# A change to a kernel

A Trainium2 kernel in raw Bass. Each change is traced through the code before it is run; then its result is given, and at the end why.

## The inputs

The reference program's inputs, by name, type and shape:

~~~text
r_item_his: int32 [512, 256]
r_seq_lens: int32 [512]
L0_rec_embedding: float32 [125000, 64]
L0_rec_gate_kernel: float32 [192, 256]
L0_rec_gate_bias: float32 [256]
L0_rec_cand_kernel: float32 [192, 128]
L0_rec_cand_bias: float32 [128]
~~~

## The kernel

This version passes the check below.

~~~python
import concourse.bass as bass
from concourse import mybir
from contextlib import ExitStack
F32 = mybir.dt.float32
F32R = mybir.dt.float32r
BF16 = mybir.dt.bfloat16
I32 = mybir.dt.int32
ALU = mybir.AluOpType
ACT = mybir.ActivationFunctionType
AX = mybir.AxisListType
P = 128
LANES = 2
HALF_STEPS = 2
QUAD_STEPS = 2 * HALF_STEPS
COLS = HALF_STEPS * LANES * P
HOLD = 2.0 ** 100
def gru_kernel(nc, item_his, seq_lens, embedding, gate_kernel, gate_bias, cand_kernel, cand_bias, out):
    B, T = item_his.shape
    N_ITEMS, D = embedding.shape
    H = cand_bias.shape[0]
    GROUPS = B // P
    assert GROUPS == 4 and H == P and 2 * D == P
    STEPS = 2 * T + 4 * QUAD_STEPS
    MASK_BLOCKS = -(-STEPS // P)
    REC = T + 2
    MAX_TURN = T // QUAD_STEPS + 1
    MAX_QUADS = MAX_TURN + T // QUAD_STEPS
    TURN_BITS = MAX_TURN.bit_length()
    QUAD_SHIFT = QUAD_STEPS.bit_length() - 1
    COPY_BITS = 4
    EARLY = 4 * HALF_STEPS
    assert EARLY <= 2 * QUAD_STEPS
    TURN_BLOCKS = -(-(MAX_QUADS + 2) // P)
    sorted_dram = nc.dram_tensor("sorted_dram", [B, REC], I32, kind="Internal").ap()
    ended_dram = nc.dram_tensor("ended_dram", [MASK_BLOCKS * P, LANES * P], BF16, kind="Internal").ap()
    turn_dram = nc.dram_tensor("turn_dram", [TURN_BLOCKS * P, LANES * P], I32, kind="Internal").ap()
    ctx = ExitStack()
    with ctx:
        def sb(name, shape, dt):
            return ctx.enter_context(nc.sbuf_tensor(name, shape, dt))
        def pb(name):
            return ctx.enter_context(nc.psum_tensor(name, [P, COLS], F32))
        def sem(name):
            return ctx.enter_context(nc.semaphore(name))
        len_row_i = sb("len_row_i", [P, B], I32)
        key_row = sb("key_row", [P, B], F32)
        number_row = sb("number_row", [P, B], F32)
        records = sb("records", [P, GROUPS, REC], I32)
        wrap = sb("wrap", [P, GROUPS, T], F32)
        number_col = sb("number_col", [P, GROUPS], F32)
        key_col = sb("key_col", [P, GROUPS], F32)
        above = sb("above", [P, GROUPS, B], F32)
        rank_f = sb("rank_f", [P, GROUPS], F32)
        ranked = sb("ranked", [P, GROUPS, REC], I32)
        items = sb("items", [P, LANES, STEPS], I32)
        shifted = sb("shifted", [P, LANES, STEPS], I32)
        early_items = sb("early_items", [P, LANES, EARLY], I32)
        turns_first = sb("turns_first", [P, LANES], I32)
        turn_col = sb("turn_col", [P, LANES], I32)
        turn_col_1 = sb("turn_col_1", [P, LANES], I32)
        turn_col_f = sb("turn_col_f", [P, LANES], F32)
        turn_bits = sb("turn_bits", [P, TURN_BITS, LANES], I32)
        before_turn = sb("before_turn", [P, LANES, T], I32)
        upper = sb("upper", [P, GROUPS], F32)
        place_f = sb("place_f", [P, GROUPS], F32)
        place_i = sb("place_i", [P, GROUPS], I32)
        to_place = sb("to_place", [P, GROUPS, B], BF16)
        len_wide = sb("len_wide", [P, GROUPS, P], BF16)
        early_f = sb("early_f", [P, GROUPS, EARLY + 1], F32)
        early_rest = sb("early_rest", [P, GROUPS, EARLY + 1], F32)
        early_part = sb("early_part", [P, GROUPS, 3, EARLY + 1], BF16)
        early_sum = sb("early_sum", [P, GROUPS, 3, EARLY + 1], F32)
        early = sb("early", [P, GROUPS, EARLY + 1], I32)
        mirror = sb("mirror", [P, GROUPS], F32)
        len_f = sb("len_f", [P, GROUPS], F32)
        ones = sb("ones", [P, P], F32)
        zeros = sb("zeros", [P, P], F32)
        ident = sb("ident", [P, P], F32)
        len_row = sb("len_row", [P, GROUPS, P], F32)
        len_up = sb("len_up", [P, GROUPS, P], I32)
        quad_row = sb("quad_row", [P, GROUPS, P], I32)
        turn_step = sb("turn_step", [P, LANES, P], F32)
        column_quads = sb("column_quads", [P, LANES, P], F32)
        most = sb("most", [P, 1], F32)
        counts = sb("counts", [P, 1 + LANES], I32)
        least = sb("least", [P, LANES], F32)
        second_end = sb("second_end", [P, LANES, P], F32)
        step_col = sb("step_col", [P, MASK_BLOCKS], F32)
        first_over = sb("first_over", [P, MASK_BLOCKS, LANES * P], F32)
        second_on = sb("second_on", [P, MASK_BLOCKS, LANES * P], F32)
        ended = sb("ended", [P, MASK_BLOCKS, LANES * P], BF16)
        turns = sb("turns", [P, TURN_BLOCKS, LANES * P], I32)
        w_x = sb("w_x", [P, 3 * H], F32)
        w_x_hi = sb("w_x_hi", [P, 3 * H], F32R)
        w_x_lo = sb("w_x_lo", [P, 3 * H], F32R)
        w_h = sb("w_h", [P, 3 * H], F32)
        bias_row = sb("bias_row", [1, 3 * H], F32)
        bias_rest = sb("bias_rest", [1, 2, 3 * H], F32)
        bias_part = sb("bias_part", [1, 4, 3 * H], BF16)
        bias_w = sb("bias_w", [4, 3 * H], BF16)
        turn_now = sb("turn_now", [P, LANES, P], I32)
        item_now = [sb(f"item_now{j}", [P, 4], I32) for j in range(2)]
        x_raw = [sb(f"x_raw{j}", [P, 4, D], F32) for j in range(2)]
        x_split = [sb(f"x_split{j}", [P, 4, 2, D], F32) for j in range(2)]
        x_parts = [sb(f"x_parts{j}", [P, COLS], F32R) for j in range(2)]
        aux = [sb(f"aux{j}", [4, COLS], BF16) for j in range(2)]
        h = [sb(f"h{l}", [P, P], F32) for l in range(LANES)]
        r_gate = [sb(f"r_gate{l}", [P, P], F32) for l in range(LANES)]
        u_gate = [sb(f"u_gate{l}", [P, P], F32) for l in range(LANES)]
        rh = [sb(f"rh{l}", [P, P], F32) for l in range(LANES)]
        fresh = [sb(f"fresh{l}", [P, P], F32) for l in range(LANES)]
        kept = [sb(f"kept{l}", [P, P], F32) for l in range(LANES)]
        cand = [sb(f"cand{l}", [P, P], F32) for l in range(LANES)]
        first_final = [sb(f"first_final{l}", [P, P], F32) for l in range(LANES)]
        final_rows = sb("final_rows", [P, GROUPS, H], F32)
        RC = [[pb(f"RC{l}{j}") for j in range(2)] for l in range(LANES)]
        U = [pb(f"U{l}") for l in range(LANES)]
        xT = [pb(f"xT{j}") for j in range(2)]
        s_in_len = sem("in_len")
        s_in_his = sem("in_his")
        s_in_w = sem("in_w")
        s_in_bias = sem("in_bias")
        s_bias_rows = sem("bias_rows")
        s_const = sem("const")
        s_pool = sem("pool_chain")
        s_dve = sem("dve_chain")
        s_w_hi = sem("w_x_hi_ready")
        s_w_lo = sem("w_x_lo_ready")
        s_ends = sem("ends_ready")
        s_cleared = sem("first_final_cleared")
        s_wrapped = sem("wrapped")
        s_bias_part = sem("bias_part_ready")
        s_bias_rest = sem("bias_rest_ready")
        s_scattered = sem("scattered")
        s_ranked = sem("ranked_landed")
        s_to_place = sem("to_place_ready")
        s_lens = sem("lens_spread")
        s_counts = sem("counts_ready")
        s_early_parts = sem("early_parts_ready")
        s_early = sem("early_items_ready")
        s_items = sem("items_ready")
        s_ended = sem("ended_ready")
        s_ended_out = sem("ended_stored")
        s_aux = sem("aux_ready")
        s_item_now = sem("item_now_ready")
        s_item_seen = sem("item_now_seen")
        s_x = [sem(f"x_landed{j}") for j in range(2)]
        s_end = [sem(f"ended_landed{j}") for j in range(2)]
        s_xT = sem("xT_ready")
        s_hi = sem("hi_ready")
        s_lo = sem("lo_ready")
        s_parts = sem("x_parts_ready")
        s_xu = sem("x_update_done")
        s_h = [sem(f"h_ready{l}") for l in range(LANES)]
        s_rpre = [sem(f"r_pre{l}") for l in range(LANES)]
        s_upre = [sem(f"u_pre{l}") for l in range(LANES)]
        s_cpre = [sem(f"c_pre{l}") for l in range(LANES)]
        s_r = [sem(f"r_gate{l}") for l in range(LANES)]
        s_u = [sem(f"u_gate{l}") for l in range(LANES)]
        s_c = [sem(f"c_ready{l}") for l in range(LANES)]
        s_rh = [sem(f"rh_ready{l}") for l in range(LANES)]
        s_kept = [sem(f"kept_ready{l}") for l in range(LANES)]
        s_fresh = [sem(f"fresh_ready{l}") for l in range(LANES)]
        s_zeroed = sem("turned_zeroed")
        s_turns = sem("turns_ready")
        s_turns_out = sem("turns_stored")
        s_turn = sem("turn_landed")
        s_turn_seen = sem("turn_seen")
        s_final = sem("final_transposed")
        s_rows = sem("first_rows_ready")
        s_rows_2 = sem("second_rows_ready")
        s_act = sem("act_table")
        s_out = sem("out_stored")
        s_loads_over = sem("loads_over")
        block = ctx.enter_context(nc.Block())
        def pair(lane):
            return slice(lane * HALF_STEPS * P, (lane + 1) * HALF_STEPS * P)
        def r_col(step):
            return slice(step * P, (step + 1) * P)
        def c_col(step):
            return r_col(HALF_STEPS + step)
        def quads(eng):
            eng.wait_ge(s_counts, 1)
            return eng.value_load(counts[0:1, 0:1], min_val=1, max_val=MAX_QUADS)
        def wrap_items(eng, link, g):
            his = records[:, g, 0:T]
            link(eng.tensor_scalar(wrap[:, g, :], his, 0.0, float(N_ITEMS), ALU.is_lt, ALU.mult))
            link(eng.tensor_tensor(wrap[:, g, :], wrap[:, g, :], his, ALU.add))
            return eng.tensor_scalar(his, wrap[:, g, :], 0.0, float(N_ITEMS - 1), ALU.max, ALU.min)
        @block.sync
        def _(sp):
            lens_1 = seq_lens.rearrange("(o b) -> o b", o=1)
            sp.dma_start(len_row_i[:, :], lens_1.to_broadcast([P, B])).then_inc(s_in_len, 16)
            sp.dma_start(records[:, :, T], seq_lens.rearrange("(p g) -> p g", g=GROUPS),
                         allow_slow_non_contiguous=True).then_inc(s_in_len, 16)
            sp.dma_start(records[:, :, 0:T], item_his.rearrange("(p g) t -> p g t", g=GROUPS)).then_inc(s_in_his, 16)
            for half in range(2):
                rows = slice(half * D, half * D + D)
                sp.dma_start(w_x[rows, 0:2 * H], gate_kernel[0:D, :]).then_inc(s_in_w, 16)
                sp.dma_start(w_x[rows, 2 * H:3 * H], cand_kernel[0:D, :]).then_inc(s_in_w, 16)
            sp.dma_start(w_h[:, 0:2 * H], gate_kernel[D:D + H, :]).then_inc(s_in_w, 16)
            sp.dma_start(w_h[:, 2 * H:3 * H], cand_kernel[D:D + H, :]).then_inc(s_in_w, 16)
            sp.dma_start(bias_row[:, 0:2 * H], gate_bias.rearrange("(o b) -> o b", o=1)).then_inc(s_in_bias, 16)
            sp.dma_start(bias_row[:, 2 * H:3 * H], cand_bias.rearrange("(o b) -> o b", o=1)).then_inc(s_in_bias, 16)
            sp.wait_ge(s_scattered, 16 * GROUPS)
            sp.dma_start(ranked[:, :, :], sorted_dram.rearrange("(g p) c -> p g c", p=P)).then_inc(s_ranked, 16)
            sp.wait_ge(s_bias_part, 3)
            sp.wait_ge(s_const, 7)
            for row in range(4):
                sp.dma_start(bias_w[row:row + 1, :], bias_part[0:1, row, :]).then_inc(s_bias_rows, 16)
            def store_ended(blk):
                sp.dma_start(ended_dram[blk * P:(blk + 1) * P, :], ended[:, blk, :]).then_inc(s_ended_out, 16)
            def store_turns(blk):
                sp.wait_ge(s_turns, blk + 1)
                sp.dma_start(turn_dram[blk * P:(blk + 1) * P, :], turns[:, blk, :]).then_inc(s_turns_out, 16)
            def load_turn(quad):
                row = turn_dram[bass.ds(quad, 1), :]
                sp.dma_start(turn_now[:, :, :].rearrange("p l b -> p (l b)"),
                             row.to_broadcast([P, LANES * P])).then_inc(s_turn, 16)
            def load_ended(j, first_step):
                rows = ended_dram[bass.ds(first_step, HALF_STEPS), :].rearrange("s (l b) -> l s b", l=LANES)
                sp.dma_start(aux[j][3:4, :].rearrange("o (l s b) -> o l s b", l=LANES, b=P),
                             rows.unsqueeze(0)).then_inc(s_end[j], 16)
            sp.wait_ge(s_ended, 1)
            store_ended(0)
            store_turns(0)
            sp.wait_ge(s_aux, 1)
            sp.wait_ge(s_ended_out, 16)
            load_ended(0, 0)
            load_ended(1, HALF_STEPS)
            sp.wait_ge(s_turns_out, 16)
            load_turn(1)
            for blk in range(1, TURN_BLOCKS):
                store_turns(blk)
            for blk in range(1, MASK_BLOCKS):
                sp.wait_ge(s_ended, blk + 1)
                store_ended(blk)
            n = quads(sp)
            sp.wait_ge(s_ended_out, 16 * MASK_BLOCKS)
            sp.wait_ge(s_turns_out, 16 * TURN_BLOCKS)
            with sp.Fori(0, n) as q:
                for j in range(2):
                    sp.wait_ge(s_xu, 2 * q + j + 1)
                    load_ended(j, q * QUAD_STEPS + QUAD_STEPS + j * HALF_STEPS)
                sp.wait_ge(s_zeroed, q + 1)
                load_turn(q + 2)
            sp.wait_ge(s_end[0], 16 * n + 16)
            sp.wait_ge(s_end[1], 16 * n + 16)
            sp.wait_ge(s_turn, 16 * n + 16)
            sp.sem_inc(s_loads_over, 1)
        @block.gpsimd
        def _(pool):
            nc.gpsimd.iota(number_row[:, :], pattern=[[1, B]], base=0, channel_multiplier=0,
                           allow_small_or_imprecise_dtypes=True).then_inc(s_const, 1)
            nc.gpsimd.iota(number_col[:, :], pattern=[[1, GROUPS]], base=0, channel_multiplier=GROUPS,
                           allow_small_or_imprecise_dtypes=True).then_inc(s_const, 1)
            nc.gpsimd.iota(records[:, :, T + 1], pattern=[[1, GROUPS]], base=0,
                           channel_multiplier=GROUPS).then_inc(s_const, 1)
            chain = [0]
            def link(ins):
                chain[0] += 1
                ins.then_inc(s_pool, 1)
                pool.wait_ge(s_pool, chain[0])
            link(nc.gpsimd.memset(ident[:, :], 0.0))
            nc.gpsimd.affine_select(out=ident[:, :], in_=ident[:, :], compare_op=ALU.not_equal, fill=1.0,
                                    base=0, pattern=[[-1, P]], channel_multiplier=1).then_inc(s_const, 1)
            nc.gpsimd.memset(zeros[:, :], 0.0)
            nc.gpsimd.memset(ones[:, :], 1.0).then_inc(s_const, 1)
            nc.gpsimd.iota(step_col[:, :], pattern=[[P, MASK_BLOCKS]], base=0, channel_multiplier=1,
                           allow_small_or_imprecise_dtypes=True).then_inc(s_const, 1)
            for j in range(2):
                last = nc.gpsimd.memset(aux[j][:, :], 1.0)
            last.then_inc(s_aux, 1)
            nc.gpsimd.memset(items[:, :, :].rearrange("p l s -> p (l s)"), 0)
            nc.gpsimd.memset(shifted[:, :, :].rearrange("p l s -> p (l s)"), 0).then_inc(s_const, 1)
            link(nc.gpsimd.memset(bias_part[0:1, 3, :], 0.0))
            link(nc.gpsimd.memset(bias_part[0:1, 3, H:2 * H], HOLD))
            for l in range(LANES):
                last = nc.gpsimd.memset(first_final[l][:, :], 0.0)
            last.then_inc(s_cleared, 1)
            nc.gpsimd.memset(h[0][:, :], 0.0).then_inc(s_h[0], 1)
            nc.gpsimd.memset(kept[1][:, :], 0.0)
            nc.gpsimd.memset(u_gate[1][:, :], 1.0)
            nc.gpsimd.memset(cand[1][:, :], 0.0).then_inc(s_c[1], 1)
            for g in range(GROUPS):
                pool.wait_ge(s_wrapped, g + 1)
                pool.indirect_dma_start(sorted_dram[:, :], bass.IndirectOffsetOnAxis(place_i[:, g:g + 1], 0),
                                        records[:, g, :], None).then_inc(s_scattered, 16)
            def gather(j, k, table, first_step):
                now = nc.gpsimd.tensor_copy(item_now[j][:, :].rearrange("p (l s) -> p l s", l=LANES),
                                            table[:, :, bass.ds(first_step, HALF_STEPS)])
                now.then_inc(s_item_now, 1)
                pool.wait_ge(s_item_now, k + 1)
                pool.sem_inc(s_item_seen, 1)
                for c in range(4):
                    pool.indirect_dma_start(x_raw[j][:, c, :], None, embedding[:, :],
                                            bass.IndirectOffsetOnAxis(item_now[j][:, c:c + 1], 0)).then_inc(s_x[j], 16)
            for i, before in enumerate((bias_row[:, :], bias_rest[:, 0, :])):
                pool.wait_ge(s_bias_part, i + 1)
                link(nc.gpsimd.tensor_tensor(bias_rest[:, i, :], before, bias_part[0:1, i, :], ALU.subtract))
                pool.sem_inc(s_bias_rest, 1)
            pool.wait_ge(s_early, 1)
            gather(0, 0, early_items, 0)
            gather(1, 1, early_items, HALF_STEPS)
            pool.wait_ge(s_lo, 1)
            gather(0, 2, early_items, 2 * HALF_STEPS)
            pool.wait_ge(s_lo, 2)
            gather(1, 3, early_items, 3 * HALF_STEPS)
            n = quads(pool)
            pool.wait_ge(s_items, 1)
            with pool.Fori(0, n) as q:
                for j in range(2):
                    pool.wait_ge(s_lo, 2 * q + j + 3)
                    gather(j, 2 * q + j + 4, items, q * QUAD_STEPS + (j + 4) * HALF_STEPS)
            pool.wait_ge(s_x[1], 64 * n + 128)
            pool.sem_inc(s_loads_over, 1)
            for g in range(GROUPS):
                if g < LANES:
                    pool.wait_ge(s_rows, g + 1)
                else:
                    pool.wait_ge(s_rows_2, g + 1 - LANES)
                pool.indirect_dma_start(out[:, :], bass.IndirectOffsetOnAxis(ranked[:, g, T + 1:T + 2], 0),
                                        final_rows[:, g, :], None).then_inc(s_out, 16)
            pool.wait_ge(s_out, 16 * GROUPS)
        @block.tensor
        def _(pe):
            for g in range(GROUPS):
                pe.wait_ge(s_to_place, g + 1)
                last = nc.tensor.matmul(xT[1][:, :], len_wide[:, g, :], to_place[:, g, :],
                                        start=g == 0, stop=g == GROUPS - 1)
            last.then_inc(s_lens, 1)
            for to in range(GROUPS):
                cols = slice(to * 3 * (EARLY + 1), (to + 1) * 3 * (EARLY + 1))
                if to == 0:
                    pe.wait_ge(s_early_parts, 1)
                for g in range(GROUPS):
                    last = nc.tensor.matmul(xT[0][:, cols], to_place[:, g, to * P:(to + 1) * P], early_part[:, g, :, :].rearrange("p t c -> p (t c)"),
                                            start=to + g == 0, stop=True, skip_group_check=True)
            last.then_inc(s_lens, 1)
            pe.wait_ge(s_bias_rows, 64)
            pe.wait_ge(s_w_lo, 1)
            n = quads(pe)
            def transposes(j, lane):
                for c in range(lane * HALF_STEPS, (lane + 1) * HALF_STEPS):
                    rows = x_split[j][:, c, :, :].rearrange("b t d -> b (t d)")
                    last = nc.tensor.transpose(xT[j][:, c * P:(c + 1) * P], rows, ident[:, :])
                return last
            def x_side(out_cols, gate, lane, j, start):
                w = slice(gate * H, (gate + 1) * H)
                nc.tensor.matmul(out_cols, w_x_hi[:, w], x_parts[j][:, pair(lane)], start=start, stop=False,
                                 skip_group_check=True)
                nc.tensor.matmul(out_cols, w_x_lo[:, w], x_parts[j][:, pair(lane)], start=False, stop=False,
                                 skip_group_check=True)
                return nc.tensor.matmul(out_cols, bias_w[:, w], aux[j][:, pair(lane)], start=False, stop=False,
                                        skip_group_check=True)
            def x_reset(j, lane):
                return x_side(RC[lane][j][:, 0:HALF_STEPS * P], 0, lane, j, True)
            def x_candidate(j, lane):
                return x_side(RC[lane][j][:, HALF_STEPS * P:], 2, lane, j, False)
            def x_update(j, lane):
                return x_side(U[lane][:, 0:HALF_STEPS * P], 1, lane, j, True)
            def x_wait(j, k, ended_landed):
                pe.wait_ge(s_parts, LANES * k + LANES)
                pe.wait_ge(s_end[j], ended_landed)
            def recur(out_cols, gate, operand):
                w = slice(gate * H, (gate + 1) * H)
                return nc.tensor.matmul(out_cols, w_h[:, w], operand, start=False, stop=True, skip_group_check=True)
            def reset(j, step, lane, s):
                pe.wait_ge(s_h[lane], s + 1)
                recur(RC[lane][j][:, r_col(step)], 0, h[lane][:, :]).then_inc(s_rpre[lane], 1)
            def update(step, lane):
                recur(U[lane][:, r_col(step)], 1, h[lane][:, :]).then_inc(s_upre[lane], 1)
            def candidate(j, step, lane, s):
                pe.wait_ge(s_rh[lane], s + 1)
                recur(RC[lane][j][:, c_col(step)], 2, rh[lane][:, :]).then_inc(s_cpre[lane], 1)
            for k in range(2):
                pe.wait_ge(s_lo, k + 1)
                transposes(k, 0)
                transposes(k, 1).then_inc(s_xT, 1)
            x_wait(0, 0, 16)
            for l in range(LANES):
                x_reset(0, l)
                x_candidate(0, l)
            reset(0, 0, 0, 0)
            with pe.Fori(0, n) as q:
                for j in range(2):
                    i = 1 - j
                    k = 2 * q + j
                    s = q * QUAD_STEPS + j * HALF_STEPS
                    x_update(j, 0)
                    update(0, 0)
                    candidate(j, 0, 0, s)
                    x_wait(i, k + 1, (q + j + 1) * 16)
                    x_reset(i, 0)
                    reset(j, 0, 1, s)
                    x_update(j, 1).then_inc(s_xu, 1)
                    update(0, 1)
                    pe.wait_ge(s_lo, k + 3)
                    transposes(j, 0)
                    reset(j, 1, 0, s + 1)
                    candidate(j, 0, 1, s)
                    update(1, 0)
                    transposes(j, 1).then_inc(s_xT, 1)
                    x_reset(i, 1)
                    candidate(j, 1, 0, s + 1)
                    x_candidate(i, 0)
                    reset(j, 1, 1, s + 1)
                    update(1, 1)
                    x_candidate(i, 1)
                    reset(i, 0, 0, s + 2)
                    candidate(j, 1, 1, s + 1)
            pe.wait_ge(s_zeroed, n)
            pe.wait_ge(s_parts, LANES * (2 * n + 2))
            for l in range(LANES):
                nc.tensor.transpose(xT[0][:, l * P:(l + 1) * P], first_final[l][:, :], ident[:, :]).then_inc(s_final, 1)
            for l in range(LANES):
                pe.wait_ge(s_h[l], n * QUAD_STEPS + 1)
                nc.tensor.transpose(xT[1][:, l * P:(l + 1) * P], h[l][:, :], ident[:, :]).then_inc(s_final, 1)
        @block.scalar
        def _(act):
            def high_part(j, k, landed, transposed):
                act.wait_ge(s_x[j], landed)
                act.wait_ge(s_xT, transposed)
                nc.scalar.copy(x_split[j][:, :, 0, :].bitcast(F32R), x_raw[j][:, :, :]).then_inc(s_hi, 1)
            def operand(j, lane, k):
                act.wait_ge(s_xT, k + 1)
                nc.scalar.copy(x_parts[j][:, pair(lane)], xT[j][:, pair(lane)]).then_inc(s_parts, 1)
            def reset(j, step, lane, s):
                act.wait_ge(s_rpre[lane], s + 1)
                nc.scalar.activation(r_gate[lane][:, :], RC[lane][j][:, r_col(step)], ACT.Sigmoid).then_inc(s_r[lane], 1)
            def update(step, lane, s):
                act.wait_ge(s_upre[lane], s + 1)
                nc.scalar.activation(u_gate[lane][:, :], U[lane][:, r_col(step)], ACT.Sigmoid).then_inc(s_u[lane], 1)
            def candidate(j, step, lane, s):
                act.wait_ge(s_cpre[lane], s + 1)
                nc.scalar.activation(cand[lane][:, :], RC[lane][j][:, c_col(step)], ACT.Tanh).then_inc(s_c[lane], 1)
            act.wait_ge(s_const, 5)
            nc.scalar.activation(r_gate[0][:, 0:1], ones[:, 0:1], ACT.Sigmoid).then_inc(s_act, 1)
            act.wait_ge(s_in_w, 96)
            nc.scalar.copy(w_x_hi[:, :], w_x[:, :]).then_inc(s_w_hi, 1)
            act.wait_ge(s_in_bias, 32)
            for i, rest in enumerate((bias_row[:, :], bias_rest[:, 0, :], bias_rest[:, 1, :])):
                if i:
                    act.wait_ge(s_bias_rest, i)
                nc.scalar.copy(bias_part[0:1, i, :], rest).then_inc(s_bias_part, 1)
            n = quads(act)
            high_part(0, 0, 64, 0)
            high_part(1, 1, 64, 0)
            for k in range(2):
                for lane in range(LANES):
                    operand(k, lane, k)
            high_part(0, 2, 128, 1)
            reset(0, 0, 0, 0)
            with act.Fori(0, n) as q:
                for j in range(2):
                    i = 1 - j
                    k = 2 * q + j
                    s = q * QUAD_STEPS + j * HALF_STEPS
                    update(0, 0, s)
                    candidate(j, 0, 0, s)
                    high_part(i, k + 3, (q + j + 2) * 64, k + 2)
                    reset(j, 0, 1, s)
                    update(0, 1, s)
                    reset(j, 1, 0, s + 1)
                    candidate(j, 0, 1, s)
                    update(1, 0, s + 1)
                    operand(j, 0, k + 2)
                    candidate(j, 1, 0, s + 1)
                    operand(j, 1, k + 2)
                    reset(j, 1, 1, s + 1)
                    update(1, 1, s + 1)
                    reset(i, 0, 0, s + 2)
                    candidate(j, 1, 1, s + 1)
            act.wait_ge(s_final, LANES)
            for l in range(LANES):
                nc.scalar.copy(final_rows[:, l, :], xT[0][:, l * P:(l + 1) * P]).then_inc(s_rows, 1)
        @block.vector
        def _(dve):
            chain = [0]
            def link(ins):
                chain[0] += 1
                ins.then_inc(s_dve, 1)
                dve.wait_ge(s_dve, chain[0])
            dve.wait_ge(s_in_len, 32)
            dve.wait_ge(s_const, 3)
            top = float(T)
            for g_len, g_num, key in ((len_row_i[:, :], number_row[:, :], key_row[:, :]),
                                      (records[:, :, T], number_col[:, :], key_col[:, :])):
                link(nc.vector.tensor_scalar(key, g_len, top, 0.0, ALU.min, ALU.max))
                if g_len.shape[1] == GROUPS:
                    link(nc.vector.tensor_copy(early_f[:, :, EARLY], key))
                link(nc.vector.scalar_tensor_tensor(key, key, float(B), g_num, ALU.mult, ALU.subtract))
            for g in range(GROUPS):
                last = nc.vector.tensor_scalar(above[:, g, :], key_row[:, :], key_col[:, g:g + 1], None, ALU.is_gt,
                                               ALU.add, accum_out=rank_f[:, g:g + 1])
            link(last)
            link(nc.vector.tensor_scalar(upper[:, :], rank_f[:, :], float(B // 2), None, ALU.is_ge))
            link(nc.vector.tensor_scalar(mirror[:, :], rank_f[:, :], -2.0, float(B + B // 2 - 1), ALU.mult, ALU.add))
            link(nc.vector.tensor_tensor(mirror[:, :], mirror[:, :], upper[:, :], ALU.mult))
            nc.vector.tensor_tensor(place_i[:, :], rank_f[:, :], mirror[:, :], ALU.add)
            nc.vector.tensor_tensor(place_f[:, :], rank_f[:, :], mirror[:, :], ALU.add)
            dve.wait_ge(s_in_his, 16)
            for g in range(GROUPS):
                wrap_items(nc.vector, link, g).then_inc(s_wrapped, 1)
            dve.wait_ge(s_wrapped, GROUPS)
            dve.wait_ge(s_const, 6)
            link(nc.vector.tensor_copy(early_f[:, :, 0:EARLY], records[:, :, 0:EARLY]))
            for g in range(GROUPS):
                nc.vector.tensor_scalar(len_wide[:, g, :], ones[:, :], early_f[:, g, EARLY:EARLY + 1], None, ALU.mult)
                nc.vector.tensor_scalar(to_place[:, g, :], number_row[:, :], place_f[:, g:g + 1], None,
                                        ALU.is_equal).then_inc(s_to_place, 1)
            link(nc.vector.tensor_copy(early_part[:, :, 0, :], early_f[:, :, :]))
            link(nc.vector.tensor_tensor(early_rest[:, :, :], early_f[:, :, :], early_part[:, :, 0, :], ALU.subtract))
            link(nc.vector.tensor_copy(early_part[:, :, 1, :], early_rest[:, :, :]))
            nc.vector.tensor_tensor(early_part[:, :, 2, :], early_rest[:, :, :], early_part[:, :, 1, :],
                                    ALU.subtract).then_inc(s_early_parts, 1)
            dve.wait_ge(s_w_hi, 1)
            nc.vector.tensor_tensor(w_x_lo[:, :], w_x[:, :], w_x_hi[:, :].bitcast(F32),
                                    ALU.subtract).then_inc(s_w_lo, 1)
            dve.wait_ge(s_lens, 1)
            first, second = slice(0, LANES), slice(LANES, 2 * LANES)
            spread = xT[1][:, :].rearrange("p (g b) -> p g b", g=GROUPS)
            nc.vector.tensor_scalar(len_up[:, first, :], spread[:, first, :], float(QUAD_STEPS), None, ALU.add)
            nc.vector.tensor_scalar(len_up[:, second, :], spread[:, second, :], float(QUAD_STEPS - 1), None, ALU.add)
            link(nc.vector.tensor_copy(len_row[:, :, :], spread))
            dve.wait_ge(s_lens, 2)
            link(nc.vector.tensor_copy(early_sum[:, :, :, :], xT[0][:, 0:GROUPS * 3 * (EARLY + 1)].rearrange(
                "p (g t c) -> p g t c", g=GROUPS, t=3)))
            link(nc.vector.tensor_tensor(early_rest[:, :, :], early_sum[:, :, 1, :], early_sum[:, :, 2, :], ALU.add))
            link(nc.vector.tensor_tensor(early[:, :, :], early_rest[:, :, :], early_sum[:, :, 0, :], ALU.add))
            nc.vector.tensor_copy(early_items[:, :, :], early[:, first, 0:EARLY])
            link(nc.vector.tensor_scalar(turn_col_1[:, :], early[:, first, EARLY], QUAD_SHIFT, None,
                                         ALU.logical_shift_right))
            nc.vector.tensor_scalar(turn_col[:, :], turn_col_1[:, :], 1.0, None, ALU.add)
            link(nc.vector.tensor_scalar(turns_first[:, :], turn_col_1[:, :], 0.0, None, ALU.is_equal))
            nc.vector.copy_predicated(early_items[:, :, QUAD_STEPS:],
                                      turns_first[:, :].unsqueeze(2).to_broadcast([P, LANES, EARLY - QUAD_STEPS]),
                                      early[:, second, 0:EARLY - QUAD_STEPS]).then_inc(s_early, 1)
            for k in range(TURN_BITS):
                nc.vector.tensor_scalar(turn_bits[:, k, :], turn_col[:, :], k, 1,
                                        ALU.logical_shift_right, ALU.bitwise_and)
            link(nc.vector.tensor_scalar(turn_col_f[:, :], turn_col[:, :], float(QUAD_STEPS), None, ALU.mult))
            for l in range(LANES):
                link(nc.vector.tensor_scalar(before_turn[:, l, :], number_row[:, 0:T], turn_col_f[:, l:l + 1], None, ALU.is_lt))
            link(nc.vector.tensor_scalar(quad_row[:, :, :], len_up[:, :, :], QUAD_SHIFT, None, ALU.logical_shift_right))
            turn_row = quad_row[:, first, :]
            nc.vector.tensor_scalar(turn_step[:, :, :], turn_row, float(QUAD_STEPS), None, ALU.mult)
            link(nc.vector.tensor_tensor(column_quads[:, :, :], turn_row, quad_row[:, second, :], ALU.add))
            nc.vector.reduce_max(most[:, :], column_quads[:, :, :], AX.XY)
            link(nc.vector.tensor_reduce(least[:, :], turn_row, AX.X, ALU.min))
            nc.vector.tensor_scalar(counts[:, 1:1 + LANES], least[:, :], -1.0, None, ALU.add)
            nc.vector.tensor_copy(counts[:, 0:1], most[:, :]).then_inc(s_counts, 1)
            nc.vector.tensor_tensor(second_end[:, :, :], len_row[:, second, :], turn_step[:, :, :],
                                    ALU.add).then_inc(s_ends, 1)
            dve.wait_ge(s_ends, 1)
            def ended_blocks(begin, end):
                for stage in range(3):
                    for blk in range(begin, end):
                        now = step_col[:, blk:blk + 1]
                        over, on = first_over[:, blk, :], second_on[:, blk, :]
                        if stage == 0:
                            last = nc.vector.tensor_scalar(over, len_row[:, first, :].rearrange("p l b -> p (l b)"),
                                                           now, None, ALU.is_le)
                        elif stage == 1:
                            last = nc.vector.scalar_tensor_tensor(on, turn_step[:, :, :].rearrange("p l b -> p (l b)"),
                                                                  now, over, ALU.is_le, ALU.subtract)
                        else:
                            nc.vector.scalar_tensor_tensor(ended[:, blk, :],
                                                           second_end[:, :, :].rearrange("p l b -> p (l b)"),
                                                           now, on, ALU.is_le, ALU.subtract).then_inc(s_ended, 1)
                    if stage < 2:
                        link(last)
            def turns_block(blk):
                nc.vector.tensor_scalar(turns[:, blk, :].rearrange("p (l b) -> p l b", l=LANES), turn_row,
                                        step_col[:, blk:blk + 1], None, ALU.is_equal).then_inc(s_turns, 1)
            def low_part(j, k):
                dve.wait_ge(s_hi, k + 1)
                nc.vector.tensor_tensor(x_split[j][:, :, 1, :], x_raw[j][:, :, :], x_split[j][:, :, 0, :],
                                        ALU.subtract).then_inc(s_lo, 1)
            ended_blocks(0, 1)
            for blk in range(TURN_BLOCKS):
                turns_block(blk)
            ended_blocks(1, 2)
            low_part(0, 0)
            ended_blocks(2, MASK_BLOCKS)
            dve.wait_ge(s_ranked, 16)
            dve.wait_ge(s_const, 7)
            src, reach = ranked[:, second, 0:T], T
            for k in range(TURN_BITS):
                shift = QUAD_STEPS << k
                bit = turn_bits[:, k, :].unsqueeze(2)
                if k < COPY_BITS:
                    dst = items if k % 2 == (COPY_BITS - 1) % 2 else shifted
                    link(nc.vector.tensor_copy(dst[:, :, 0:reach], src[:, :, 0:reach]))
                    link(nc.vector.copy_predicated(dst[:, :, shift:shift + reach], bit.to_broadcast([P, LANES, reach]),
                                                   src[:, :, 0:reach]))
                    src = dst
                else:
                    to = min(STEPS, reach + shift)
                    while to > shift:
                        begin = max(shift, (to - 1) // shift * shift)
                        link(nc.vector.copy_predicated(items[:, :, begin:to], bit.to_broadcast([P, LANES, to - begin]),
                                                       items[:, :, begin - shift:to - shift]))
                        to = begin
                reach = min(STEPS, reach + shift)
                if k == 1:
                    low_part(1, 1)
                if k == TURN_BITS - 2:
                    low_part(0, 2)
            nc.vector.copy_predicated(items[:, :, 0:T], before_turn[:, :, :], ranked[:, first, 0:T]).then_inc(s_items, 1)
            dve.wait_ge(s_cleared, 1)
            def reset(lane, s):
                dve.wait_ge(s_r[lane], s + 1)
                nc.vector.tensor_tensor(rh[lane][:, :], r_gate[lane][:, :], h[lane][:, :],
                                        ALU.mult).then_inc(s_rh[lane], 1)
            def keep(lane, s):
                dve.wait_ge(s_u[lane], s + 1)
                nc.vector.tensor_tensor(kept[lane][:, :], u_gate[lane][:, :], h[lane][:, :],
                                        ALU.mult).then_inc(s_kept[lane], 1)
            def put_away(lane, s):
                dve.wait_ge(s_h[lane], s + 1)
                dve.sem_inc(s_turn_seen, 1)
                nc.vector.copy_predicated(first_final[lane][:, :], turn_now[:, lane, :], h[lane][:, :])
            def drop(lane, s):
                dve.wait_ge(s_kept[lane], s + 1)
                dve.sem_inc(s_turn_seen, 1)
                return nc.vector.copy_predicated(kept[lane][:, :], turn_now[:, lane, :], zeros[:, :])
            def blend(lane, count):
                dve.wait_ge(s_c[lane], count)
                nc.vector.scalar_tensor_tensor(fresh[lane][:, :], u_gate[lane][:, :], 1.0, cand[lane][:, :],
                                               ALU.subtract, ALU.mult).then_inc(s_fresh[lane], 1)
            def new_state(lane, count):
                dve.wait_ge(s_fresh[lane], count)
                nc.vector.tensor_tensor(h[lane][:, :], kept[lane][:, :], fresh[lane][:, :],
                                        ALU.subtract).then_inc(s_h[lane], 1)
            n = quads(dve)
            lane_0_begins, lane_1_begins = (
                dve.value_load(counts[0:1, 1 + l:2 + l], min_val=0, max_val=MAX_TURN - 1) for l in range(LANES))
            def quad(q, turning):
                for j in range(2):
                    for step in range(HALF_STEPS):
                        s = q * QUAD_STEPS + j * HALF_STEPS + step
                        last = j == 1 and step == HALF_STEPS - 1
                        reset(0, s)
                        blend(1, s + 1)
                        new_state(1, s + 1)
                        keep(0, s)
                        if last:
                            dve.wait_ge(s_turn, 16 * q + 16)
                            dve.sem_inc(s_turn_seen, 1)
                            for lane in turning:
                                put_away(lane, s)
                            if 0 in turning:
                                ins = drop(0, s)
                                if 1 not in turning:
                                    ins.then_inc(s_zeroed, 1)
                        blend(0, s + 1)
                        new_state(0, s + 1)
                        reset(1, s)
                        keep(1, s)
                        if last and 1 in turning:
                            drop(1, s).then_inc(s_zeroed, 1)
                        if j != step:
                            low_part(1 - j, 2 * q + j + 3)
                        if last and not turning:
                            dve.sem_inc(s_zeroed, 1)
            with dve.If(lane_1_begins > 0):
                with dve.Fori(0, lane_1_begins) as q:
                    quad(q, ())
            with dve.If(lane_0_begins > lane_1_begins):
                with dve.Fori(lane_1_begins, lane_0_begins) as q:
                    quad(q, (1,))
            quad(lane_0_begins, (1, 0))
            with dve.If(n > lane_0_begins + 1):
                with dve.Fori(lane_0_begins + 1, n) as q:
                    quad(q, (0,))
            blend(1, n * QUAD_STEPS + 1)
            new_state(1, n * QUAD_STEPS + 1)
            dve.wait_ge(s_final, GROUPS)
            for l in range(LANES):
                nc.vector.tensor_copy(final_rows[:, LANES + l, :], xT[1][:, l * P:(l + 1) * P]).then_inc(s_rows_2, 1)
_INS = ["r_item_his", "r_seq_lens", "L0_rec_embedding", "L0_rec_gate_kernel", "L0_rec_gate_bias",
        "L0_rec_cand_kernel", "L0_rec_cand_bias"]
def kernel(**inputs):
    import numpy as _np
    import concourse.bacc as _bacc
    from concourse import mybir as _mybir
    from concourse.bass_utils import run_bass_kernel_spmd as _run
    nc = _bacc.Bacc("TRN2", target_bir_lowering=False, num_devices=1)
    arrays, args = {}, []
    for name in _INS:
        a = _np.ascontiguousarray(inputs[name])
        arrays[f"in_{name}_dram"] = a
        args.append(nc.dram_tensor(f"in_{name}_dram", a.shape, _mybir.dt.from_np(a.dtype), kind="ExternalInput").ap())
    shape = (inputs["r_item_his"].shape[0], inputs["L0_rec_cand_bias"].shape[0])
    args.append(nc.dram_tensor("out_0_dram", shape, _mybir.dt.float32, kind="ExternalOutput").ap())
    gru_kernel(nc, *args)
    r = _run(nc, [arrays], core_ids=[0])
    return r.results[0]["out_0_dram"]
~~~

## The check

Each version is built for the chip and then run in the instruction-level simulator with its race detector on. The run must end, and the outputs must be finite and agree with the reference within bounds. A version can fail by a data race, a semaphore race, a deadlock, NaN or inf, wrong values, a read of memory that it has not written, or a refusal by the build. The simulator fills memory that was never written with NaN and refuses most reads of bytes that still belong to an earlier tile. The race detector takes semaphore waits and drains, with what follows from them, as order. Queue order serves between TensorE's matmuls and transposes, except in the row-tile case below; on another engine it does not order a compute instruction's write after an earlier compute instruction's read, whatever the distance. It also counts as data races, when nothing orders them, two engines on one PSUM bank and 32-partition quadrant, reads included; two matmuls from different row tiles of one tiling mode into one bank and quadrant; and two Pool instructions in which different Q7 cores both read or both write the same 16 partitions, the cores being counted from each operand's start partition. A wait on an engine's compute instruction covers its earlier compute instructions. Most reads of SBUF or PSUM bytes last written under another tensor's name are refused, padding included.

## Change 1, to the kernel above

~~~diff
--- before.py
+++ after.py
@@ -161,7 +161,7 @@
         s_rh = [sem(f"rh_ready{l}") for l in range(LANES)]
         s_kept = [sem(f"kept_ready{l}") for l in range(LANES)]
         s_fresh = [sem(f"fresh_ready{l}") for l in range(LANES)]
-        s_zeroed = sem("turned_zeroed")
+        s_turned = sem("turns_made")
         s_turns = sem("turns_ready")
         s_turns_out = sem("turns_stored")
         s_turn = sem("turn_landed")
@@ -229,7 +229,7 @@
             load_ended(0, 0)
             load_ended(1, HALF_STEPS)
             sp.wait_ge(s_turns_out, 16)
-            load_turn(1)
+            load_turn(0)
             for blk in range(1, TURN_BLOCKS):
                 store_turns(blk)
             for blk in range(1, MASK_BLOCKS):
@@ -239,11 +239,11 @@
             sp.wait_ge(s_ended_out, 16 * MASK_BLOCKS)
             sp.wait_ge(s_turns_out, 16 * TURN_BLOCKS)
             with sp.Fori(0, n) as q:
+                sp.wait_ge(s_turned, q + 1)
+                load_turn(q + 1)
                 for j in range(2):
                     sp.wait_ge(s_xu, 2 * q + j + 1)
                     load_ended(j, q * QUAD_STEPS + QUAD_STEPS + j * HALF_STEPS)
-                sp.wait_ge(s_zeroed, q + 1)
-                load_turn(q + 2)
             sp.wait_ge(s_end[0], 16 * n + 16)
             sp.wait_ge(s_end[1], 16 * n + 16)
             sp.wait_ge(s_turn, 16 * n + 16)
@@ -279,7 +279,8 @@
                 last = nc.gpsimd.memset(first_final[l][:, :], 0.0)
             last.then_inc(s_cleared, 1)
             nc.gpsimd.memset(h[0][:, :], 0.0).then_inc(s_h[0], 1)
-            nc.gpsimd.memset(kept[1][:, :], 0.0)
+            for l in range(LANES):
+                nc.gpsimd.memset(kept[l][:, :], 0.0).then_inc(s_kept[l], 1)
             nc.gpsimd.memset(u_gate[1][:, :], 1.0)
             nc.gpsimd.memset(cand[1][:, :], 0.0).then_inc(s_c[1], 1)
             for g in range(GROUPS):
@@ -409,7 +410,7 @@
                     x_candidate(i, 1)
                     reset(i, 0, 0, s + 2)
                     candidate(j, 1, 1, s + 1)
-            pe.wait_ge(s_zeroed, n)
+            pe.wait_ge(s_h[0], n * QUAD_STEPS + 1)
             pe.wait_ge(s_parts, LANES * (2 * n + 2))
             for l in range(LANES):
                 nc.tensor.transpose(xT[0][:, l * P:(l + 1) * P], first_final[l][:, :], ident[:, :]).then_inc(s_final, 1)
@@ -621,8 +622,8 @@
                 dve.wait_ge(s_h[lane], s + 1)
                 dve.sem_inc(s_turn_seen, 1)
                 nc.vector.copy_predicated(first_final[lane][:, :], turn_now[:, lane, :], h[lane][:, :])
-            def drop(lane, s):
-                dve.wait_ge(s_kept[lane], s + 1)
+            def drop(lane, count):
+                dve.wait_ge(s_kept[lane], count)
                 dve.sem_inc(s_turn_seen, 1)
                 return nc.vector.copy_predicated(kept[lane][:, :], turn_now[:, lane, :], zeros[:, :])
             def blend(lane, count):
@@ -636,41 +637,47 @@
             n = quads(dve)
             lane_0_begins, lane_1_begins = (
                 dve.value_load(counts[0:1, 1 + l:2 + l], min_val=0, max_val=MAX_TURN - 1) for l in range(LANES))
-            def quad(q, turning):
+            def quad(q, turning, last_of_1=False):
                 for j in range(2):
                     for step in range(HALF_STEPS):
                         s = q * QUAD_STEPS + j * HALF_STEPS + step
-                        last = j == 1 and step == HALF_STEPS - 1
+                        begins = j == 0 and step == 0
+                        ends = j == 1 and step == HALF_STEPS - 1
                         reset(0, s)
+                        if ends:
+                            dve.wait_ge(s_turn, 16 * q + 32)
+                            dve.sem_inc(s_turn_seen, 1)
+                        if begins and 1 in turning:
+                            dve.wait_ge(s_turn, 16 * q + 16)
+                            drop(1, s + 1).then_inc(s_turned, 1)
                         blend(1, s + 1)
+                        if begins and 1 not in turning:
+                            dve.wait_ge(s_turn, 16 * q + 16)
+                            dve.wait_ge(s_fresh[1], s + 1)
+                            dve.sem_inc(s_turned, 1)
+                        if ends and 0 in turning:
+                            put_away(0, s)
                         new_state(1, s + 1)
+                        if ends and 1 in turning:
+                            put_away(1, s)
                         keep(0, s)
-                        if last:
-                            dve.wait_ge(s_turn, 16 * q + 16)
-                            dve.sem_inc(s_turn_seen, 1)
-                            for lane in turning:
-                                put_away(lane, s)
-                            if 0 in turning:
-                                ins = drop(0, s)
-                                if 1 not in turning:
-                                    ins.then_inc(s_zeroed, 1)
+                        if ends and 0 in turning:
+                            drop(0, s + 2)
                         blend(0, s + 1)
                         new_state(0, s + 1)
                         reset(1, s)
                         keep(1, s)
-                        if last and 1 in turning:
-                            drop(1, s).then_inc(s_zeroed, 1)
+                        if ends and last_of_1:
+                            drop(1, s + 2)
                         if j != step:
                             low_part(1 - j, 2 * q + j + 3)
-                        if last and not turning:
-                            dve.sem_inc(s_zeroed, 1)
             with dve.If(lane_1_begins > 0):
                 with dve.Fori(0, lane_1_begins) as q:
                     quad(q, ())
             with dve.If(lane_0_begins > lane_1_begins):
                 with dve.Fori(lane_1_begins, lane_0_begins) as q:
                     quad(q, (1,))
-            quad(lane_0_begins, (1, 0))
+            quad(lane_0_begins, (0, 1), last_of_1=True)
             with dve.If(n > lane_0_begins + 1):
                 with dve.Fori(lane_0_begins + 1, n) as q:
                     quad(q, (0,))
~~~

### Trace

1. Hunks in order.
- `s_zeroed` is replaced by `s_turned`.
- SP preloads row 0 instead of row 1 into `turn_now`.
- SP loop: the turn load moves before the two `load_ended` calls, waits `s_turned` q+1 and loads row q+1.
- Pool: `kept[0]` is now cleared too, and both memsets increment `s_kept[l]`.
- PE tail: waits `s_h[0]` 4n+1 in place of `s_zeroed` n.
- `drop` takes an explicit count.
- `quad`: lane 1's drop moves to the next quad's first step, `put_away` calls move, `s_turned` is signalled at the first step, and the `s_turn` wait at the last step becomes 16q+32.
- The middle quad is called with `(0, 1), last_of_1=True`.

2. Which row does `turn_now` hold? `load_turn(0)` takes `s_turn` to 16; iteration q loads row q+1 and takes it to 16q+32. The wait at the first step, 16q+16, sees row q; at the last step 16q+32 sees row q+1. The old code also compared against row q+1 at the last step of quad q. Turn numbers are at least 1, since `len_up` adds QUAD_STEPS before the shift, so row 0 marks no column. Rows read now stop at n, below the old n+1, all inside `turn_dram`.

3. Is lane 1's state zeroed at the right step? In step s `new_state(1, s + 1)` forms the state before step s. For a turn t, quad t-1 puts away `h[1]` at step 4t-1. At step 4t, `drop(1, s + 1)` clears `kept[1]`, which `keep(1, 4t-1)` made, and then `new_state(1, 4t+1)` gives 0 - fresh. The mask holds the column at step 4t-1, so u is 1 and fresh is 0. The new state is 0, as before.

4. Can a lane 1 turn be missed at a boundary between loops? Quads 0 to lane_1_begins-1 end with rows up to lane_1_begins, one below the least lane 1 turn. Quads with `(1,)` drop at their first step with row q; the middle quad does too. Ranks put the longer lengths in lane 0, so lane 1's largest turn is at most lane_0_begins+1. That row is seen at the end of the middle quad, and `last_of_1` drops it there after `keep(1, s)`. The later `(0,)` quads need no lane 1 drop, and an empty last loop changes nothing.

5. Counts on `s_kept`. The memset makes 1, and `keep(lane, s)` makes s+2. At the first step of quad q, before `keep(1, 4q)`, the value is 4q+1, which is what `drop(1, s + 1)` needs. For q=0 with lane_1_begins 0 it is the memset's 1. After keep in the last step, 4q+5 = s+2, as `drop(0, s + 2)` and `drop(1, s + 2)` ask.

6. Does the new memset of `kept[0]` race with `keep(0, 0)`? The `s_h[0]` increment is on an earlier Pool instruction, so it does not cover this memset. `blend(1, 1)` waits `s_c[1]` 1 first, and that increment is on the `cand[1]` memset, later on Pool than both kept memsets. `keep(0, 0)` follows it on DVE, so the data and the two `s_kept` increments are ordered.

7. DVE order among the moved instructions.
- Begin drop then `new_state(1)`: `blend(1, s + 1)` is issued after the drop, and new_state waits for its `s_fresh[1]`, which covers the drop.
- `put_away(0, s)` reads `h[0]` at `s_h[0]` s+1. The next write, `new_state(0, s + 1)`, waits for `blend(0)`, issued later.
- `put_away(1, s)` waits `s_h[1]` s+1, which `new_state(1, s + 1)` has just raised. The next write of `h[1]` waits on the following `blend(1)`, which covers the read.
- End drop of lane 1 waits for keep; the next quad's `blend(1)` covers it.
- `drop(0, s + 2)` sits before `blend(0)`, which `new_state(0)` waits for.
All close on a wait rather than on queue order.

8. Can the DMA overwrite `turn_now` under a reader? Load q+1 waits `s_turned` q+1. With lane 1 turning, that increment is on the begin drop's completion, which covers the previous quad's put_aways and drops. Otherwise DVE waits `s_fresh[1]` s+1, made by a blend behind those readers, and only then runs `sem_inc`. With `turning=()` there are no readers. Readers of row q+1 stand behind 16q+32; the next quad's begin drop asks the same value and precedes the next release.

9. Semaphore ordering. Only one turn load is in flight: each follows an `s_turned` which follows the wait for its predecessor. Increments of `s_turned`, from an instruction in one quad and from the sequencer in another, are separated by DVE's wait at the next quad's `s_turn`, which needs SP to have passed the earlier value. No two can meet the same wait.

10. Deadlock from the SP reorder? In iteration q, SP first needs DVE's first step of quad q. That step needs `s_r[0]` 4q+1, `s_c[1]` 4q+1 and row q; all come from the preceding quad or the prologue. PE in quad q, j=0 needs `s_end[1]` 16(q+1), loaded one iteration earlier or preloaded. At j=1 it needs `s_end[0]` 16(q+2), whose load waits `s_turned` q+1 and `s_xu` 2q+1, both before that point. For q=0: row 0, `s_turned` 1, row 1, `s_xu` 1, `s_xu` 2. DVE's last step waits for row 1, which SP issues before any of this quad's `s_xu` waits. At q=n-1 the last load brings `s_turn` to 16n+16, matching SP's final wait. No cycle forms.

11. PE tail. `s_h[0]` reaches 4n+1 in the last `new_state(0, 4n)`, issued after both lanes' last put_aways, and its wait covers both. The bank of `xT[0]` is still guarded by `s_parts` 2(2n+2). The final `h` transposes keep their own waits.

12. Legality: no new operand shapes or buffers are introduced. `copy_predicated` has the same operands, and the kept memset is on SBUF from Pool. The `s_turn_seen` increments still stand before each predicated copy. `zeros` is written on Pool before `ones`, covered by earlier constant waits.

13. Weighing. The riskiest new access is the reload of `turn_now` at the first step, after the previous quad's predicated reads; `dve.wait_ge(s_fresh[1], s + 1)` or the drop's own `then_inc(s_turned, 1)` closes it. Next is the `kept[0]` memset, closed by `s_c[1]`. No fault was found in values, order or progress, so the forecast is a pass.

Verdict before the run: it passes the check (chance of passing: 88 in 100).

### Result

The version passed the check.

## Why change 1 passed

A near version failed with a data race:

~~~text
RaceCondition: Single-core race (core 0)
WRITE(turn_now) without proper synchronization with prior op READ(turn_now) which is DVE instruction #1743, but this WRITE is only synchronized with DVE instructions through #1742. The current op is SDMA packets on HWDGE queue of SP (qSPDynamicHW) engines 0,1,2,3,4,5,6,7,8,9,10,11,12,13,14,15 (#167 on engine 0).
Prior Instruction I-1255 : DVE CopyPredicated out=[dt.float32@kept1_set:[[128, 128], [1, 128]]] in=[dt.int32@turn_now_set+128:[[256, 128], [1, 128]], dt.float32@zeros_set:[[128, 128], [1, 128]]] 
[cut]
~~~

From that version to this one:

~~~diff
--- before.py
+++ after.py
@@ -648,11 +648,12 @@
                             dve.wait_ge(s_turn, 16 * q + 32)
                             dve.sem_inc(s_turn_seen, 1)
-                        if begins:
+                        if begins and 1 in turning:
                             dve.wait_ge(s_turn, 16 * q + 16)
-                            if 1 in turning:
-                                drop(1, s + 1).then_inc(s_turned, 1)
-                            else:
-                                dve.sem_inc(s_turned, 1)
+                            drop(1, s + 1).then_inc(s_turned, 1)
                         blend(1, s + 1)
+                        if begins and 1 not in turning:
+                            dve.wait_ge(s_turn, 16 * q + 16)
+                            dve.wait_ge(s_fresh[1], s + 1)
+                            dve.sem_inc(s_turned, 1)
                         if ends and 0 in turning:
                             put_away(0, s)
~~~

The riskiest access is SP's reload of `turn_now`, released by `s_turned`, against DVE's predicated reads of it.

The message names a `CopyPredicated` into `kept1` whose mask starts at `turn_now` offset 128, which is lane 1. In the near version the begin drop carries `then_inc(s_turned, 1)`, so the code points to the other lane 1 drop: `drop(1, s + 2)` under `last_of_1`. The next quad is `(0,)`. There the near version ran a bare `dve.sem_inc(s_turned, 1)` straight after the `s_turn` wait. DVE had waited for `keep(1, s)` (likely #1742), since the drop needs `s_kept`, but nothing waited for the drop itself, #1743. SP could therefore overwrite the mask.

This version moves the signal behind `blend(1, s + 1)` and adds `dve.wait_ge(s_fresh[1], s + 1)`. That blend is issued after the drop, and by the check's rule a wait on an engine's compute instruction covers its earlier compute instructions. When lane 1 turns, the drop's own `then_inc` does the work.

The deciding rule is that a sequencer increment does not signal completion of earlier engine instructions that no wait or drain of its engine before it covers. The message shows this, and the Trainium skill's PSUM page states it for an increment on a trailing nop. On a chip: not run.

The trace in hindsight. The forecast was right. Step 8 decided it: it puts the bare increment behind `s_fresh[1]` s+1, "made by a blend behind those readers", the wait the near version lacked. Recounted: `s_turn` goes from 16 to 16n+16, `keep` brings `s_kept` to s+2, which is 4q+5 at a quad's last step, and `s_h[0]` ends at 4n+1. The pass also settles, for the simulator, the `kept[0]` memset of step 6, the reordered SP loop of step 10 and the PE tail of step 11.

To carry over. When a change moves a release signal for a reloaded buffer onto a sequencer increment, find the last instruction of each engine that reads the buffer, and check that a wait or drain of the signalling engine before the increment covers it, for example a wait on that instruction or on a later compute instruction of the same engine, or, where the reader is its own, an explicit drain.
